# A change to a kernel

A Trainium2 kernel in Tile. Each change is traced through the code before it is run; then its result is given, and at the end why.

## The inputs

From the reference program:

~~~python
kernel_name = 'mk_xattn_ffn_d2_seqx_r4_8e1316'
~~~

The reference program's inputs, by name, type and shape:

~~~text
x: float32 [16, 112, 256]
ctx_1024: float32 [16, 375, 256]
mask_1x1xSxS2_ff0: float32 [1, 1, 112, 375]
mask_BxS_bk1: bool [16, 112]
L0_xattn_wq: float32 [256, 256]
L0_xattn_wk: float32 [256, 256]
L0_xattn_wv: float32 [256, 256]
L0_xattn_wo: float32 [256, 256]
L0_ffn_wr: float32 [8, 256]
L0_ffn_w1: float32 [8, 256, 1024]
L0_ffn_b1: float32 [8, 1024]
L0_ffn_w2: float32 [8, 1024, 256]
L0_ffn_b2: float32 [8, 256]
L1_ffn_gate_w: float32 [256, 8]
L1_ffn_w1: float32 [8, 256, 1024]
L1_ffn_w2: float32 [8, 1024, 256]
L1_ffn_w3: float32 [8, 256, 1024]
~~~

## The kernel

This version passes the check below. Parts that the changes do not touch are left out, as marked.

~~~python
from contextlib import ExitStack
import concourse.bass as bass
import concourse.tile as tile
from concourse import mybir
from concourse.masks import make_identity
from concourse._compat import with_exitstack
F32 = mybir.dt.float32
I32 = mybir.dt.int32
U32 = mybir.dt.uint32
U8 = mybir.dt.uint8
AF = mybir.ActivationFunctionType
ALU = mybir.AluOpType
AX = mybir.AxisListType
PSUM = bass.MemoryType.PSUM
DRAM = bass.MemoryType.DRAM
B, S, S2, D = 16, 112, 375, 256
H, HD = 16, 16
E, F = 8, 1024
KC = D // 128
FC = F // 128
NK, KT = 3, 125
T = B * S
TOP_K = 2
CAP = max(8, int(max(1, T * TOP_K // E) * 1.25))
NJ = CAP // S
ROWS = E * CAP
FULL = T
CAP1 = 640
ST = 128
NG = 4
GROUPS = ((0, 4), (4, 4), (8, 4), (12, 2), (14, 1), (15, 1))
LOADS = ((0, 1), (1, 3), (4, 4), (8, 4), (12, 4))
W = D + 4
EPS = 1e-5
NEG_BIG = 1.0e9
BIG = 3.0e38
JITTER2 = 0.02
assert CAP == NJ * S and S2 == NK * KT and CAP1 == 5 * ST and (FULL - CAP1) % (3 * ST) == 0
@with_exitstack
def xattn_ffn_kernel(ctx: ExitStack, tc: tile.TileContext, a: dict, out: bass.AP):
    nc = tc.nc
    const = ctx.enter_context(tc.tile_pool(name="const", bufs=1))
    dram = ctx.enter_context(tc.tile_pool(name="dram", bufs=1, space=DRAM))
    wpool = ctx.enter_context(tc.tile_pool(name="wpool", bufs=2))
    small = ctx.enter_context(tc.tile_pool(name="small", bufs=2))
    ident = const.tile([128, 128], F32, name="ident")
    make_identity(nc, ident)
    ones = const.tile([S, S], F32, name="ones")
    nc.gpsimd.memset(ones, 1.0)
    before = const.tile([S, S], F32, name="before")
# ... lines 51 to 53 left out
    iota8 = const.tile([S, E], F32, name="iota8")
    nc.gpsimd.iota(iota8, pattern=[[1, E]], base=0, channel_multiplier=0, allow_small_or_imprecise_dtypes=True)
    zeros = const.tile([128, D], F32, name="zeros")
    nc.gpsimd.memset(zeros, 0.0)
    empty = const.tile([S, NJ, W - D], F32, name="empty")
    nc.gpsimd.memset(empty, 0.0)
    nc.gpsimd.iota(
        empty[:, :, W - D - 1], pattern=[[S, NJ]], base=T, channel_multiplier=1, allow_small_or_imprecise_dtypes=True
    )
    numbers = const.tile([S, B], F32, name="numbers")
    nc.gpsimd.iota(numbers, pattern=[[S, B]], base=0, channel_multiplier=1, allow_small_or_imprecise_dtypes=True)
    xg = dram.tile([ROWS + E * T, W], F32, name="xg")
    xd = dram.tile([T + CAP, D], F32, name="xd")
    xg1 = dram.tile([E * FULL, D], F32, name="xg1")
    yg1 = dram.tile([E * FULL, D], F32, name="yg1")
    x = const.tile([S, B, D], F32, name="x")
    dest = const.tile([S, B, TOP_K], I32, name="dest")
    macc = const.tile([S, B + 1, E], F32, name="macc")
    nc.gpsimd.memset(macc[:, 0, :], 0.0)
    bias1 = const.tile([S, B], F32, name="bias1")
    wrT = const.tile([128, KC, E], F32, name="wrT")
    gw = const.tile([128, KC, E], F32, name="gw")
    b1T = const.tile([128, E, FC], F32, name="b1T")
    mults = const.tile([S, B, TOP_K], F32, name="mults")
    dest1 = const.tile([S, B, TOP_K], I32, name="dest1")
    macc1 = const.tile([S, B + 1, E], F32, name="macc1")
    nc.gpsimd.memset(macc1[:, 0, :], 0.0)
    most = const.tile([1, 1], I32, name="most")
    def w_in(src, e, name, pool=wpool):
        t = pool.tile([128, KC, F], F32, tag="w", name=f"{name}_{e}")
        nc.sync.dma_start(out=t, in_=src[e].rearrange("(k p) f -> p k f", p=128))
        return t
    def w_out(src, e, name, pool=wpool):
        t = pool.tile([128, FC, D], F32, tag="w", name=f"{name}_{e}")
        nc.sync.dma_start(out=t, in_=src[e].rearrange("(k p) d -> p k d", p=128))
        return t
    def of_group(n, shape, name, dtype=F32):
        return small.tile([S, 4, *shape], dtype, tag=name, name=name, bufs=3)[:, :n]
    def stats(mv, j, xt):
        st = small.tile([S, 6], F32, tag="st", name="st")
        nc.vector.bn_stats(out=st, in_=xt)
        nc.vector.bn_aggr(out=mv[:, j, :], in_=st)
    def rstd_of(mv, n, pool=False):
        v = small.tile([S, n], F32, tag=f"var{n}", name="var")
        nc.vector.tensor_scalar(v, mv[:, :, 1], EPS, None, ALU.add)
        r = small.tile([S, n], F32, tag=f"rstd{n}", name="rstd", bufs=4)
        nc.vector.tensor_scalar(r.bitcast(I32), v.bitcast(I32), 1, None, ALU.arith_shift_right)
        nc.vector.tensor_scalar(r.bitcast(I32), r.bitcast(I32), -1.0, float(0x5F3759DF), ALU.mult, ALU.add)
        t = small.tile([S, n], F32, tag=f"newton{n}", name="newton")
        if pool:
            for _ in range(3):
                nc.gpsimd.tensor_tensor(t, r, r, ALU.mult)
                nc.gpsimd.tensor_tensor(t, t, v, ALU.mult)
                nc.gpsimd.tensor_scalar(t, t, -0.5, 1.5, ALU.mult, ALU.add)
                nc.gpsimd.tensor_tensor(r, r, t, ALU.mult)
            return r
        nc.vector.tensor_scalar(v, v, -0.5, None, ALU.mult)
        for _ in range(3):
            if n == 1:
                nc.vector.scalar_tensor_tensor(t, r, r, v, ALU.mult, ALU.mult)
            else:
                nc.vector.tensor_tensor(t, r, r, ALU.mult)
                nc.vector.tensor_tensor(t, t, v, ALU.mult)
            nc.vector.scalar_tensor_tensor(r, t, 1.5, r, ALU.add, ALU.mult)
        return r
    def normed(pool, mv, rstd, j, xt, tag, bufs=2):
        xn = pool.tile([S, W], F32, tag=tag, name=tag, bufs=bufs)
        nc.vector.tensor_scalar(xn[:, :D], xt, mv[:, j, 0:1], rstd[:, j : j + 1], ALU.subtract, ALU.mult)
        return xn
    def transposed(psum, tag, dst, src):
        ps = psum.tile([128, KC, S], F32, tag=tag, name="ps_t")
        for k in range(KC):
            nc.tensor.transpose(ps[:, k, :], src[:, k * 128 : (k + 1) * 128], ident[:S, :S])
        nc.scalar.copy(dst, ps)
    def top2(lg, n):
        srt = of_group(n, [8], "srt")
        ind = of_group(n, [8], "ind", U32)
# ... lines 131 to 133 left out
        num = of_group(n, [TOP_K], "num")
        nc.vector.tensor_copy(num, ind[:, :, 0:TOP_K])
        oh = of_group(n, [TOP_K, E], "oh")
        full = [S, n, TOP_K, E]
# ... lines 138 to 143 left out
        return srt, num, oh
    def choices(acc, t0, oh, n):
        m = of_group(n, [E], "m")
        nc.vector.tensor_tensor(m, oh[:, :, 0, :], oh[:, :, 1, :], ALU.add)
        for j in range(n):
            nc.vector.tensor_tensor(acc[:, t0 + j + 1, :], acc[:, t0 + j, :], m[:, j, :], ALU.add)
        return m
    def places(psum, tag, acc, t0, oh, m, n):
        psp = psum.tile([S, n, E], F32, tag=tag, name="ps_p")
        nc.tensor.matmul(psp, before, m, start=True, stop=False)
        nc.tensor.matmul(psp, ones, acc[:, t0 : t0 + n, :], start=False, stop=True)
        pr = of_group(n, [TOP_K, E], "pr")
        nc.vector.tensor_tensor(pr, oh, psp.unsqueeze(2).to_broadcast([S, n, TOP_K, E]), ALU.mult)
        pos = of_group(n, [TOP_K], "pos")
        nc.vector.tensor_reduce(pos, pr, AX.X, ALU.add)
        return pos
    scattered = {"xg": [], "xg1": []}
    def scatter(name, slots, rows, src):
        inst = nc.gpsimd.indirect_dma_start(
            out=slots[:, :], out_offset=bass.IndirectOffsetOnAxis(ap=rows, axis=0), in_=src, in_offset=None
        ).ins
        if scattered[name]:
            tc.declare_no_dep(inst, group=name, reason="other rows")
        tc.add_to_no_dep_group(name, inst)
        scattered[name].append(inst)
    def after_scatters(name, load):
        wait_for(load.ins, scattered[name])
    def wait_for(inst, others):
        for other in others:
            tc.add_manual_dep(
                inst, other.name,
                mybir.DependencyInfo(mybir.DependencyClass.Sync, mybir.DependencyReason.DATA), reason="order",
            )
    def add_to_tokens(name, e, total, token, y, added):
        inst = nc.gpsimd.indirect_dma_start(
            out=total[:, :], out_offset=bass.IndirectOffsetOnAxis(ap=token, axis=0), in_=y, in_offset=None,
            compute_op=ALU.add,
        ).ins
        group = f"{name}{e}"
        if added[-1]:
            tc.declare_no_dep(inst, group=group, reason="other rows")
        tc.add_to_no_dep_group(group, inst)
        wait_for(inst, added[-2])
        added[-1].append(inst)
    cstack = ExitStack()
    cpool = cstack.enter_context(tc.tile_pool(name="cpool", bufs=1))
    c_nat = [cpool.tile([KT, NK, D], F32, name=f"c_{b}") for b in range(B)]
    c_T = [cpool.tile([128, KC, S2], F32, name=f"cT_{b}") for b in range(B)]
    with tc.tile_pool(name="aw", bufs=1) as aw, tc.tile_pool(name="ap", bufs=2) as ap, tc.tile_pool(
        name="ps_sc", bufs=4, space=PSUM
    ) as ps_sc, tc.tile_pool(name="ps_t", bufs=3, space=PSUM) as ps_t, tc.tile_pool(
        name="ps_av", bufs=1, space=PSUM
    ) as ps_av:
        wq = aw.tile([128, KC, D], F32, name="wq")
        wk = aw.tile([128, KC, D], F32, name="wk")
        wv = aw.tile([128, KC, D], F32, name="wv")
        wo = aw.tile([128, KC, D], F32, name="wo")
        nmask = aw.tile([S, S2], F32, name="nmask")
        mrow = aw.tile([B, S], U8, name="mrow")
        wr_nat = ap.tile([E, D], F32, tag="xn2", name="wr_nat", bufs=6)
        b1_nat = ap.tile([E * FC, 128], F32, tag="xT", name="b1_nat", bufs=1)
        vs = [aw.tile([KT, NK, H, 2 * HD], F32, name=f"v_{i}") for i in range(2)]
        par = aw.tile([128, 2], F32, name="par")
        def load_c(b):
            nc.sync.dma_start(out=c_nat[b], in_=a["ctx_1024"][b].rearrange("(c p) d -> p c d", p=KT))
        def load_x(b0, n):
            nc.sync.dma_start(out=x[:, b0 : b0 + n, :], in_=a["x"][b0 : b0 + n].rearrange("b s d -> s b d"))
        def load_w(q, t, n):
            q.dma_start(out=t, in_=a[f"L0_xattn_{n}"].rearrange("(k p) f -> p k f", p=128))
# ... lines 213 to 248 left out
        based = [
            nc.sync.dma_start(
                out=xd[T : T + CAP, :].rearrange("(j p) d -> p j d", p=S),
                in_=zeros[:S].unsqueeze(1).to_broadcast([S, NJ, D]),
            ).ins
        ]
        w1_next, w2_next = w_in(a["L0_ffn_w1"], 0, "w1"), w_out(a["L0_ffn_w2"], 0, "w2")
        for slots in (xg1, yg1):
            for e in range(E):
                nc.sync.dma_start(
                    out=slots[e * FULL : (e + 1) * FULL, :].rearrange("(p r) d -> p r d", p=128),
                    in_=zeros.unsqueeze(1).to_broadcast([128, FULL // 128, D]),
                )
        for v in vs:
            nc.gpsimd.memset(v, 1.0)
        band = ap.tile([128, 2, 4, HD], F32, tag="raw", name="band", bufs=1)
        nc.vector.tensor_copy(band, ident.rearrange("q (i p d) -> q p i d", i=4, p=2))
        nc.vector.tensor_reduce(par, band.rearrange("q p i d -> q p (i d)"), AX.X, ALU.add)
        nc.vector.tensor_scalar(par, par, -1.0 / HD**0.5, None, ALU.mult)
        QB = 2
        group_of = {b: g for g, (t0, n) in enumerate(GROUPS) for b in range(t0, t0 + n)}
        qTs, kTs, avs, raws, oTs, xTs, xn1, xn2, lgs, routed, turned = ({} for _ in range(11))
        def bank(name):
            return ps_t.tile([128, 512], F32, tag="t", name=name)
        def context_T(b):
            for k in range(KC):
                ps = bank("ps_c")
                for c in range(NK):
                    nc.tensor.transpose(
                        ps[:, c * KT : (c + 1) * KT], c_nat[b][:, c, k * 128 : (k + 1) * 128], ident[:KT, :KT]
                    )
                if k:
                    nc.vector.tensor_copy(c_T[b][:, k, :], ps[:, :S2])
                else:
                    nc.scalar.copy(c_T[b][:, k, :], ps[:, :S2])
        def key_T(b, c):
            if c == 0:
                kTs[b] = ap.tile([128, KC, S2], F32, tag="kT", name="kT")
            ps = bank("ps_k")
            for k in range(KC):
                nc.tensor.matmul(
                    ps[:, :S2], wk[:, k, c * 128 : (c + 1) * 128], c_T[b][:, k, :], start=(k == 0), stop=(k == KC - 1)
                )
            nc.scalar.copy(kTs[b][:, c, :], ps[:, :S2])
# ... lines 293 to 307 left out
        def layer_norm1(g):
            mv = small.tile([S, QB, 2], F32, tag="mv1", name="mv1")
            for j in range(QB):
                stats(mv, j, x[:, g * QB + j, :])
            xn1[g] = mv, rstd_of(mv, QB, True)
        def normed1(g):
            mv, rstd = xn1[g]
            xn1[g] = [normed(ap, mv, rstd, j, x[:, g * QB + j, :], "xn") for j in range(QB)]
        def query_n(g):
            xnT = ap.tile([128, KC, QB * S], F32, tag="xnT", name="xnT", bufs=1)
            ps = bank("ps_x")
            for j, xn in enumerate(xn1.pop(g)):
                for k in range(KC):
                    o = (k * QB + j) * S
                    nc.tensor.transpose(ps[:, o : o + S], xn[:, k * 128 : (k + 1) * 128], ident[:S, :S])
            nc.scalar.copy(xnT, ps[:, : KC * QB * S].rearrange("p (k s) -> p k s", k=KC))
            qTs[g] = xnT
        def query_T(g):
            xnT = qTs[g]
            qT = qTs[g] = ap.tile([128, 2, KC, QB * S], F32, tag="qT", name="qT")
# ... lines 328 to 337 left out
        def queries_first(b):
            raw = raws.pop(b)
            ps = bank("ps_r")
            for n in range(NG):
                nc.tensor.transpose(ps[:S, n * 128 : (n + 1) * 128], raw[:, n, :], ident)
            src = ps[:S, :].rearrange("s (n i w) -> s n i w", n=NG, i=4)
            rs = small.tile([S, NG, 4, 1], F32, tag="rs", name="rs")
            nc.vector.reciprocal(rs, src[:, :, :, HD : HD + 1])
            o = ap.tile([S, NG, 4, HD], F32, tag="o", name="o", bufs=1)
            nc.vector.tensor_tensor(o, src[:, :, :, 0:HD], rs.to_broadcast([S, NG, 4, HD]), ALU.mult)
            raws[b] = o
        def heads_first(b):
            o = raws.pop(b).rearrange("s n i d -> s (n i d)")
            oTs[b] = ap.tile([128, KC, S], F32, tag="oT", name="oT", bufs=1)
            ps = bank("ps_u")
            for k in range(KC):
                nc.tensor.transpose(ps[:, k * S : (k + 1) * S], o[:, k * 128 : (k + 1) * 128], ident[:S, :S])
            nc.scalar.copy(oTs[b], ps[:, : KC * S].rearrange("p (k s) -> p k s", k=KC))
        def output(b):
            oT = oTs.pop(b)
            ps = bank("ps_o")
            for k in range(KC):
                nc.tensor.matmul(ps[:S, :D], oT[:, k, :], wo[:, k, :], start=(k == 0), stop=(k == KC - 1))
            nc.vector.tensor_tensor(x[:, b, :], ps[:S, :D], x[:, b, :], ALU.add)
            based.append(nc.sync.dma_start(out=xd[b * S : (b + 1) * S, :], in_=x[:, b, :]).ins)
            mv = small.tile([S, 1, 2], F32, tag="mv2", name="mv2")
            stats(mv, 0, x[:, b, :])
            xn2[b] = mv, rstd_of(mv, 1, b + 1 < B)
        def normed2(b):
            mv, rstd = xn2[b]
            xn2[b] = normed(ap, mv, rstd, 0, x[:, b, :], "xn2", 6)
        def routing_T(b):
            xTs[b] = ap.tile([128, KC, S], F32, tag="xT", name="xT", bufs=1)
            ps = bank("ps_xT")
            for k in range(KC):
                nc.tensor.transpose(ps[:, k * S : (k + 1) * S], xn2[b][:, k * 128 : (k + 1) * 128], ident[:S, :S])
            nc.scalar.copy(xTs[b], ps[:, : KC * S].rearrange("p (k s) -> p k s", k=KC))
        def logits(b):
            g = group_of[b]
            t0, n = GROUPS[g]
            if b == t0:
                lgs[g] = of_group(n, [E], "lg")
            xT = xTs.pop(b)
            ps = bank("ps_l")
            for k in range(KC):
                nc.tensor.matmul(ps[:S, :E], xT[:, k, :], wrT[:, k, :], start=(k == 0), stop=(k == KC - 1))
            nc.vector.tensor_copy(lgs[g][:, b - t0, :], ps[:S, :E])
# ... lines 385 to 402 left out
        def route_b(g):
            t0, n = GROUPS[g]
            num, oh, m = routed.pop(g)
            pos = places(ps_t, "t", macc, t0, oh, m, n)
            row = of_group(n, [TOP_K], "row")
            nc.vector.scalar_tensor_tensor(row, num, float(CAP), pos, ALU.mult, ALU.add)
            over = of_group(n, [TOP_K], "over")
            nc.vector.tensor_scalar(over, num, float(T - CAP), float(ROWS), ALU.mult, ALU.add)
            nc.vector.scalar_tensor_tensor(over, pos, float(CAP), over, ALU.is_ge, ALU.mult)
            nc.vector.tensor_tensor(dest[:, t0 : t0 + n, :], row, over, ALU.add)
            for j in range(n):
                for k in range(TOP_K):
                    scatter("xg", xg, dest[:, t0 + j, k : k + 1], xn2[t0 + j])
        def scores(k):
            b, n = divmod(k, NG)
            c, p = n // 2, n % 2
            qT, kT = qTs[b // QB], kTs[b]
            q0 = (b % QB) * S
            ps = []
            for i in range(4):
                r = slice(32 * i, 32 * i + 32)
                t = ps_sc.tile([S, S2], F32, tag="sc", name="ps_s")
                nc.tensor.matmul(t, qT[r, p, c, q0 : q0 + S], kT[r, c, :], start=True, stop=True)
                ps.append(t)
            return ps, small.tile([S, 4], F32, tag="nmx", name="nmx"), []
        def least(got, i):
            ps, nmx, ss = got
            s = ap.tile([S, S2], F32, tag="s", name="s", bufs=8)
            nc.vector.tensor_tensor_reduce(
                out=s, in0=ps[i], in1=nmask, scale=1.0, scalar=BIG, op0=ALU.add, op1=ALU.min,
                accum_out=nmx[:, i : i + 1],
            )
            ss.append(s)
        def exps(got, i):
            nc.scalar.activation(got[2][i], got[2][i], AF.Exp, bias=got[1][:, i : i + 1], scale=-1.0)
        def turn(k, got, c):
            pt = bank("ps_at")
            for i, s in enumerate(got[2]):
                nc.tensor.transpose(pt[:KT, i * S : (i + 1) * S], s[:, c * KT : (c + 1) * KT], ident[:S, :S])
            aT = ap.tile([KT, 4, S], F32, tag="aT", name="aT", bufs=4)
            src = pt[:KT, : 4 * S].rearrange("k (i s) -> k i s", i=4)
            if c == 1:
                nc.vector.tensor_copy(aT, src)
            else:
                nc.scalar.copy(aT, src)
            turned[k, c] = aT
        def weigh(k, c):
            b, n = divmod(k, NG)
            aT = turned.pop((k, c))
            if b not in avs:
                avs[b] = ps_av.tile([128, NG, S], F32, tag="av", name="av")
# ... lines 454 to 462 left out
            if n == NG - 1 and c == NK - 1:
                raws[b] = ap.tile([128, NG, S], F32, tag="raw", name="raw", bufs=1)
                nc.scalar.copy(raws[b], avs.pop(b))
        def small_T():
            mrow_f = ap.tile([B, S], F32, tag="raw", name="mrow_f", bufs=1)
# ... lines 468 to 478 left out
        STEPS = NG * B
        beside = {}
        def put(step, place, f, *args):
            beside.setdefault((step, place), []).append((f, args))
        for b in range(B):
# ... lines 484 to 502 left out
        for g, (t0, n) in enumerate(GROUPS):
# ... lines 504 to 521 left out
                def place(i):
                    for f, args in beside.get((step, i), ()):
                        f(*args)
# ... lines 525 to 554 left out
    HALVES = ((0, 3), (3, 2))
    with tc.tile_pool(name="fp", bufs=2) as fp, tc.tile_pool(name="fw", bufs=2) as fw, tc.tile_pool(name="ps_ft", bufs=2, space=PSUM) as ps_ft, tc.tile_pool(
        name="ps_fh", bufs=3, space=PSUM
    ) as ps_fh, tc.tile_pool(name="ps_fy", bufs=2, space=PSUM) as ps_fy:
        def load_slots(e):
            t = fp.tile([S, NJ, W], F32, tag="xs", name="xs")
            load = nc.sync.dma_start(
                out=t, in_=xg[e * CAP : (e + 1) * CAP, :].rearrange("(j p) d -> p j d", p=S)
            )
            after_scatters("xg", load)
            b2 = fp.tile([S, D], F32, tag="b2", name="b2")
            nc.sync.dma_start(out=b2, in_=a["L0_ffn_b2"][e : e + 1, :].to_broadcast([S, D]))
            return t, b2
        def weights_of(xs, e):
            gate = fp.tile([S, NJ], F32, tag="gate", name="gate", bufs=3)
            nc.vector.scalar_tensor_tensor(gate, xs[:, :, D + 2], float(e), xs[:, :, D + 1], ALU.is_equal, ALU.mult)
            nc.vector.tensor_tensor(gate, gate, xs[:, :, D], ALU.add)
            token = fp.tile([S, NJ], I32, tag="token", name="token", bufs=3)
            nc.vector.tensor_copy(token, xs[:, :, D + 3])
            return gate, token
        def hidden0(xsT, w1, e, half):
            j0, nj = HALVES[half]
            hT = fp.tile([128, FC, 3 * S], F32, tag="hT", name="hT")
            for f in range(FC):
                ps = ps_fh.tile([128, 3 * S], F32, tag="h", name="ps_h")
# ... lines 580 to 592 left out
        def result0(e, hT, w2, b2, half, gate, token):
# ... lines 594 to 596 left out
            for j in range(nj):
                ps = ps_fy.tile([S, D], F32, tag="y", name="ps_y")
# ... lines 599 to 602 left out
                y = fp.tile([S, D], F32, tag="y", name="y", bufs=4)
# ... lines 604 to 606 left out
        nxt = load_slots(0)
        pending = None
        for e in range(E):
# ... lines 610 to 616 left out
            xsT = fp.tile([128, KC, CAP], F32, tag="xsT", name="xsT")
            for j in range(NJ):
                ps = ps_ft.tile([128, KC, S], F32, tag="t", name="ps_t")
# ... lines 620 to 628 left out
    with tc.tile_pool(name="bp", bufs=2) as bp, tc.tile_pool(name="ps_bs", bufs=2, space=PSUM) as ps_bs, tc.tile_pool(
        name="ps_bt", bufs=3, space=PSUM
    ) as ps_bt, tc.tile_pool(name="ps_bo", bufs=2, space=PSUM) as ps_bo, tc.tile_pool(
        name="ps_bl", bufs=1, space=PSUM
    ) as ps_bl:
        for t0, n in LOADS:
            load = nc.sync.dma_start(
                out=x[:, t0 : t0 + n, :], in_=xd[t0 * S : (t0 + n) * S, :].rearrange("(b s) d -> s b d", s=S)
            )
            wait_for(load.ins, added[-1])
        mv3s, norm3, xn3, qTs, ss, aTs, pos_ = ({} for _ in range(7))
        mv4s, norm4, xn4, xT4, psl, chosen = ({} for _ in range(6))
        group_of = {b: g for g, (t0, n) in enumerate(GROUPS) for b in range(t0, t0 + n)}
        load_of = {b: i for i, (t0, n) in enumerate(LOADS) for b in range(t0, t0 + n)}
        lg = bp.tile([S, B, E], F32, name="lg_all", bufs=1)
        srt = bp.tile([S, B, 8], F32, name="srt_all", bufs=1)
        oh = bp.tile([S, B, TOP_K, E], F32, name="oh_all", bufs=1)
        def scaled(mv, n, pool, name):
            rstd = rstd_of(mv, n, pool)
            shift = bp.tile([S, n], F32, tag=f"{name}{n}", name=name, bufs=3)
            nc.vector.scalar_tensor_tensor(shift, mv[:, :, 0], -1.0, rstd, ALU.mult, ALU.mult)
            return rstd, shift
        def rows(at, j, b, tag, bufs):
            rstd, shift = at
            xn = bp.tile([S, D], F32, tag=tag, name=tag, bufs=bufs)
            nc.scalar.activation(xn, x[:, b, :], AF.Identity, bias=shift[:, j : j + 1], scale=rstd[:, j : j + 1])
            return xn
        def stats3(b):
            i = load_of[b]
            t0, n = LOADS[i]
            if b == t0:
                mv3s[i] = bp.tile([S, n, 2], F32, tag=f"mv3{n}", name="mv3")
            stats(mv3s[i], b - t0, x[:, b, :])
            if b == t0 + n - 1:
                norm3[i] = scaled(mv3s.pop(i), n, t0 > 1, "shift3")
        def normed3(b):
            i = load_of[b]
            xn3[b] = rows(norm3[i], b - LOADS[i][0], b, "xn3", 3)
        def query(b):
            xn = xn3.pop(b)
            ps = ps_bt.tile([128, 512], F32, tag="t", name="ps_q")
            for k in range(KC):
                nc.tensor.transpose(ps[:, k * S : (k + 1) * S], xn[:, k * 128 : (k + 1) * 128], ident[:S, :S])
            qTs[b] = bp.tile([128, KC, S], F32, tag="qT", name="qT")
            nc.scalar.activation(
                qTs[b], ps[:, : KC * S].rearrange("p (k s) -> p k s", k=KC), AF.Copy, scale=-1.0 / D**0.5
            )
        def scores(b):
            qT = qTs.pop(b)
            ps = ps_bs.tile([S, S2], F32, tag="s", name="ps_s")
            for k in range(KC):
                nc.tensor.matmul(ps, qT[:, k, :], c_T[b][:, k, :], start=(k == 0), stop=(k == KC - 1))
            s = bp.tile([S, S2], F32, tag="s", name="s", bufs=3)
            nm = small.tile([S, 1], F32, tag="nm", name="nm", bufs=3)
            nc.vector.tensor_tensor_reduce(
                out=s, in0=ps, in1=bias1[:, b : b + 1].to_broadcast([S, S2]), scale=1.0, scalar=BIG,
                op0=ALU.add, op1=ALU.min, accum_out=nm,
            )
            ss[b] = s, nm, small.tile([S, 1], F32, tag="sm", name="sm", bufs=4)
        def exps(b):
            s, nm, sm = ss[b]
            nc.scalar.activation(s, s, AF.Exp, bias=nm, scale=-1.0, accum_out=sm)
        def turn(b):
            s, _, sm = ss.pop(b)
            ps = ps_bt.tile([128, 512], F32, tag="t", name="ps_at")
            for c in range(NK):
                nc.tensor.transpose(ps[:KT, c * S : (c + 1) * S], s[:, c * KT : (c + 1) * KT], ident[:S, :S])
            aT = bp.tile([KT, NK, S], F32, tag="aT", name="aT", bufs=3)
            nc.scalar.copy(aT, ps[:KT, : NK * S].rearrange("k (c s) -> k c s", c=NK))
            aTs[b] = aT, sm
        def weigh(b):
            aT, sm = aTs.pop(b)
            po = ps_bo.tile([S, D], F32, tag="o", name="ps_o")
            for c in range(NK):
                nc.tensor.matmul(po, aT[:, c, :], c_nat[b][:, c, :], start=(c == 0), stop=(c == NK - 1))
            pos_[b] = po, sm
        def finish(b):
            po, sm = pos_.pop(b)
            rs = small.tile([S, 1], F32, tag="rs", name="rs")
            nc.vector.reciprocal(rs, sm)
            nc.vector.scalar_tensor_tensor(x[:, b, :], po, rs, x[:, b, :], ALU.mult, ALU.add)
            g = group_of[b]
            t0, n = GROUPS[g]
            if b == t0:
                mv4s[g] = bp.tile([S, n, 2], F32, tag=f"mv4{n}", name="mv4")
            stats(mv4s[g], b - t0, x[:, b, :])
            if b == t0 + n - 1:
                norm4[g] = scaled(mv4s.pop(g), n, g == 0, "shift4")
        def normed4(b):
            g = group_of[b]
            xn4[b] = rows(norm4[g], b - GROUPS[g][0], b, "xn4", 10)
        def routing_T(b):
            ps = ps_bt.tile([128, 512], F32, tag="t", name="ps_xT")
            for k in range(KC):
                nc.tensor.transpose(ps[:, k * S : (k + 1) * S], xn4[b][:, k * 128 : (k + 1) * 128], ident[:S, :S])
            xT4[b] = bp.tile([128, KC, S], F32, tag="xT", name="xT", bufs=5)
            nc.scalar.copy(xT4[b], ps[:, : KC * S].rearrange("p (k s) -> p k s", k=KC))
        def logits(b):
            g = group_of[b]
            t0, n = GROUPS[g]
            if b == t0:
                psl[g] = ps_bl.tile([S, n, E], F32, tag="l", name="ps_l")
            xT = xT4.pop(b)
            for k in range(KC):
                nc.tensor.matmul(psl[g][:, b - t0, :], xT[:, k, :], gw[:, k, :], start=(k == 0), stop=(k == KC - 1))
            if b == t0 + n - 1:
                nc.scalar.copy(lg[:, t0 : t0 + n, :], psl.pop(g))
        def route_a(g):
            t0, n = GROUPS[g]
            t = slice(t0, t0 + n)
            ind = of_group(n, [8], "ind", U32)
            for j in range(n):
                nc.vector.max(srt[:, t0 + j, :], lg[:, t0 + j, :])
                nc.vector.max_index(ind[:, j, :], srt[:, t0 + j, :], lg[:, t0 + j, :])
            num = of_group(n, [TOP_K], "num")
            nc.vector.tensor_copy(num, ind[:, :, 0:TOP_K])
            full = [S, n, TOP_K, E]
            nc.vector.tensor_tensor(
                oh[:, t],
                iota8.unsqueeze(1).unsqueeze(1).to_broadcast(full),
                num.unsqueeze(3).to_broadcast(full),
                ALU.is_equal,
            )
            chosen[g] = num, choices(macc1, t0, oh[:, t], n)
        def route_b(g):
            t0, n = GROUPS[g]
            num, m = chosen.pop(g)
            pos = places(ps_bl, "l", macc1, t0, oh[:, t0 : t0 + n], m, n)
            nc.vector.scalar_tensor_tensor(dest1[:, t0 : t0 + n, :], num, float(FULL), pos, ALU.mult, ALU.add)
            for j in range(n):
                for k in range(TOP_K):
                    scatter("xg1", xg1, dest1[:, t0 + j, k : k + 1], xn4[t0 + j])
        def multipliers():
            full = [S, B, TOP_K, E]
            thr = srt[:, :, 0:TOP_K].unsqueeze(3).to_broadcast(full)
            ab = bp.tile([S, B, E], F32, name="ab", bufs=1)
            nc.vector.scalar_tensor_tensor(ab, lg, -1.0, lg, ALU.mult, ALU.max)
            f = bp.tile(full, F32, name="f", bufs=1)
            nc.vector.tensor_tensor(f, ab.unsqueeze(2).to_broadcast(full), thr, ALU.max)
            d = bp.tile(full, F32, name="d", bufs=1)
            nc.vector.tensor_tensor(d, thr, lg.unsqueeze(2).to_broadcast(full), ALU.subtract)
            nc.vector.scalar_tensor_tensor(f, f, JITTER2, d, ALU.mult, ALU.is_ge)
            nc.vector.tensor_tensor(f[:, :, 1, :], f[:, :, 1, :], oh[:, :, 0, :], ALU.is_gt)
            nc.vector.tensor_scalar(d, d, 0.0, None, ALU.max)
            nc.scalar.activation(d, d, AF.Exp, scale=-1.0)
            nc.vector.tensor_tensor(d, d, f, ALU.mult)
            nc.vector.tensor_reduce(mults, d, AX.X, ALU.add)
            nc.vector.reciprocal(mults, mults)
        beside = {}
        def put(step, place, f, *args):
            beside.setdefault((step, place), []).append((f, args))
        for b in range(4, B):
            put((0, 0, 1, 1, 2, 2, 3, 3, 4, 5, 6, 7)[b - 4], 1, stats3, b)
        for g, (t0, n) in enumerate(GROUPS):
# ... lines 783 to 792 left out
        with tc.manual_schedule(engines=engines):
# ... lines 794 to 800 left out
                def place(i):
                    for f, args in beside.get((step, i), ()):
                        f(*args)
# ... lines 804 to 818 left out
            pst = ps_bl.tile([S, E], F32, tag="l", name="ps_n")
# ... lines 820 to 823 left out
    with tc.tile_pool(name="gp", bufs=2) as gp, tc.tile_pool(
        name="vpool", bufs=2
    ) as vpool, tc.tile_pool(name="gw", bufs=2) as gwp, tc.tile_pool(name="ps_gh", bufs=2, space=PSUM) as ps_gh, tc.tile_pool(
        name="ps_gy", bufs=2, space=PSUM
    ) as ps_gy, tc.tile_pool(name="ps_gt", bufs=2, space=PSUM) as ps_gt:
        MAXT = 3
        def slots1(e, r0, nt):
            xs = gp.tile([ST, CAP1 // ST, D], F32, tag="xs", name="xs")
            row = e * FULL + r0
            load = nc.sync.dma_start(
                out=xs[:, :nt, :], in_=xg1[row : row + nt * ST, :].rearrange("(j p) d -> p j d", p=ST)
            )
            after_scatters("xg1", load)
            xT = gp.tile([128, KC, CAP1], F32, tag="xT", name="xT")
            for j in range(nt):
                ps = ps_gt.tile([128, KC, ST], F32, tag="t", name="ps_t")
                for k in range(KC):
                    nc.tensor.transpose(ps[:, k, :], xs[:, j, k * 128 : (k + 1) * 128], ident)
                nc.vector.tensor_copy(xT[:, :, j * ST : (j + 1) * ST], ps)
            return xT
        def hidden1(w1, w3, xT, j0, nt):
            n = nt * ST
            hT = gp.tile([128, FC, MAXT * ST], F32, tag="hT", name="hT")
            for f in range(FC):
                p1 = ps_gh.tile([128, MAXT * ST], F32, tag="h1", name="ps_h1")
                p3 = ps_gh.tile([128, MAXT * ST], F32, tag="h3", name="ps_h3")
                for w, ps in ((w1, p1), (w3, p3)):
                    for k in range(KC):
                        nc.tensor.matmul(
                            ps[:, :n],
                            w[:, k, f * 128 : (f + 1) * 128],
                            xT[:, k, j0 * ST : j0 * ST + n],
                            start=(k == 0),
                            stop=(k == KC - 1),
                        )
                si = gp.tile([128, MAXT * ST], F32, tag="si", name="si")
                nc.scalar.activation(si[:, :n], p1[:, :n], AF.Silu)
                nc.vector.tensor_tensor(hT[:, f, :n], p3[:, :n], si[:, :n], ALU.mult)
            return hT
        def result1(hT, w2, row, nt):
            y = gp.tile([ST, MAXT, D], F32, tag="y", name="y")
            for j in range(nt):
                ps = ps_gy.tile([ST, D], F32, tag="y", name="ps_y")
                for f in range(FC):
                    nc.tensor.matmul(
                        ps, hT[:, f, j * ST : (j + 1) * ST], w2[:, f, :], start=(f == 0), stop=(f == FC - 1)
                    )
                nc.vector.tensor_copy(y[:, j, :], ps)
            nc.sync.dma_start(
                out=yg1[row : row + nt * ST, :].rearrange("(j p) d -> p j d", p=ST), in_=y[:, :nt, :]
            )
        def weights1(e):
            pool = gwp if e % 2 else wpool
            w1, w3 = w_in(a["L1_ffn_w1"], e, "v1", pool), w_in(a["L1_ffn_w3"], e, "v3", pool)
            return w1, w3, w_out(a["L1_ffn_w2"], e, "v2", vpool)
        pending = None
        xT = slots1(0, 0, CAP1 // ST)
        for e in range(E):
            w1, w3, w2 = weights1(e)
            xT_next = None
            for j0, nt in ((0, 3), (3, 2)):
                hT = hidden1(w1, w3, xT, j0, nt)
                if j0 == 0 and e + 1 < E:
                    xT_next = slots1(e + 1, 0, CAP1 // ST)
                if pending is not None:
                    result1(*pending)
                pending = (hT, w2, e * FULL + j0 * ST, nt)
            xT = xT_next
        result1(*pending)
        n_most = nc.values_load(most[0:1, 0:1], min_val=0, max_val=T)
        with tc.If(n_most > CAP1):
            for e in range(E):
                w1, w3, w2 = weights1(e)
                for r0 in range(CAP1, FULL, MAXT * ST):
                    hT = hidden1(w1, w3, slots1(e, r0, MAXT), 0, MAXT)
                    result1(hT, w2, e * FULL + r0, MAXT)
        for t in range(B):
            for k in range(TOP_K):
                yt = gp.tile([S, D], F32, tag="yt", name="yt", bufs=8)
                nc.gpsimd.indirect_dma_start(
                    out=yt,
                    out_offset=None,
                    in_=yg1[:, :],
                    in_offset=bass.IndirectOffsetOnAxis(ap=dest1[:, t, k : k + 1], axis=0),
                )
                nc.vector.scalar_tensor_tensor(
                    x[:, t, :], yt, mults[:, t, k : k + 1], x[:, t, :], ALU.mult, ALU.add
                )
            nc.sync.dma_start(out=out[t], in_=x[:, t, :])
_INS = [
# ... lines 914 to 917 left out
_OUT = (B, S, D)
def kernel(**inputs):
# ... lines 920 to 924 left out
    for name in _INS:
        arr = np.ascontiguousarray(inputs[name])
        arrays[f"in_{name}"] = arr
        aps[name] = nc.dram_tensor(f"in_{name}", arr.shape, mybir.dt.from_np(arr.dtype), kind="ExternalInput").ap()
    out = nc.dram_tensor("out_0", _OUT, F32, kind="ExternalOutput").ap()
# ... lines 930 to 934 left out
~~~

## The check

Each version is built for the chip and then run in the instruction-level simulator with its race detector on. The run must end, and the outputs must be finite and agree with the reference within bounds. A version can fail by a data race, a semaphore race, a deadlock, NaN or inf, wrong values, a read of memory that it has not written, or a refusal by the build. The simulator fills memory that was never written with NaN and refuses most reads of bytes that still belong to an earlier tile. Tile gives a tile its slot at its first write; tiles of one tag take their slots in the order in which the code first writes them, while other ready work may be reordered; a deadlock over slots is found when the kernel is built.

## Change 1, to the kernel above

~~~diff
--- before.py
+++ after.py
@@ -31,6 +31,7 @@
 GROUPS = ((0, 4), (4, 4), (8, 4), (12, 2), (14, 1), (15, 1))
 LOADS = ((0, 1), (1, 3), (4, 4), (8, 4), (12, 4))
 W = D + 4
+W1 = D + 1
 EPS = 1e-5
 NEG_BIG = 1.0e9
 BIG = 3.0e38
@@ -60,12 +61,17 @@
     nc.gpsimd.iota(
         empty[:, :, W - D - 1], pattern=[[S, NJ]], base=T, channel_multiplier=1, allow_small_or_imprecise_dtypes=True
     )
+    empty1 = const.tile([128, FULL // 128], F32, name="empty1")
+    nc.gpsimd.iota(
+        empty1, pattern=[[128, FULL // 128]], base=T, channel_multiplier=1, allow_small_or_imprecise_dtypes=True
+    )
     numbers = const.tile([S, B], F32, name="numbers")
     nc.gpsimd.iota(numbers, pattern=[[S, B]], base=0, channel_multiplier=1, allow_small_or_imprecise_dtypes=True)
     xg = dram.tile([ROWS + E * T, W], F32, name="xg")
     xd = dram.tile([T + CAP, D], F32, name="xd")
-    xg1 = dram.tile([E * FULL, D], F32, name="xg1")
-    yg1 = dram.tile([E * FULL, D], F32, name="yg1")
+    xg1 = dram.tile([E * FULL, W1], F32, name="xg1")
+    yd = dram.tile([T + FULL, D], F32, name="yd")
+    mt = dram.tile([T + FULL, 4], F32, name="mt")
     x = const.tile([S, B, D], F32, name="x")
     dest = const.tile([S, B, TOP_K], I32, name="dest")
     macc = const.tile([S, B + 1, E], F32, name="macc")
@@ -74,7 +80,6 @@
     wrT = const.tile([128, KC, E], F32, name="wrT")
     gw = const.tile([128, KC, E], F32, name="gw")
     b1T = const.tile([128, E, FC], F32, name="b1T")
-    mults = const.tile([S, B, TOP_K], F32, name="mults")
     dest1 = const.tile([S, B, TOP_K], I32, name="dest1")
     macc1 = const.tile([S, B + 1, E], F32, name="macc1")
     nc.gpsimd.memset(macc1[:, 0, :], 0.0)
@@ -253,12 +258,25 @@
             ).ins
         ]
         w1_next, w2_next = w_in(a["L0_ffn_w1"], 0, "w1"), w_out(a["L0_ffn_w2"], 0, "w2")
-        for slots in (xg1, yg1):
-            for e in range(E):
-                nc.sync.dma_start(
-                    out=slots[e * FULL : (e + 1) * FULL, :].rearrange("(p r) d -> p r d", p=128),
-                    in_=zeros.unsqueeze(1).to_broadcast([128, FULL // 128, D]),
-                )
+        nc.sync.dma_start(
+            out=xg1[0:FULL, :D].rearrange("(r p) d -> p r d", p=128),
+            in_=zeros.unsqueeze(1).to_broadcast([128, FULL // 128, D]),
+        )
+        nc.sync.dma_start(
+            out=xg1[0:FULL, D:W1].rearrange("(r p) d -> p r d", p=128), in_=empty1.unsqueeze(2)
+        )
+        for e in range(1, E):
+            nc.sync.dma_start(out=xg1[e * FULL : (e + 1) * FULL, :], in_=xg1[0:FULL, :])
+        based1 = [
+            nc.sync.dma_start(
+                out=yd[T : T + FULL, :].rearrange("(r p) d -> p r d", p=128),
+                in_=zeros.unsqueeze(1).to_broadcast([128, FULL // 128, D]),
+            ).ins
+        ]
+        nc.sync.dma_start(
+            out=mt[T : T + FULL, :].rearrange("(p r) d -> p r d", p=128),
+            in_=zeros[:, : FULL // 128 * 4].rearrange("p (r d) -> p r d", d=4),
+        )
         for v in vs:
             nc.gpsimd.memset(v, 1.0)
         band = ap.tile([128, 2, 4, HD], F32, tag="raw", name="band", bufs=1)
@@ -637,21 +655,26 @@
             )
             wait_for(load.ins, added[-1])
         mv3s, norm3, xn3, qTs, ss, aTs, pos_ = ({} for _ in range(7))
-        mv4s, norm4, xn4, xT4, psl, chosen = ({} for _ in range(6))
+        mv4s, norm4, xn4, xT4, psl, ms = ({} for _ in range(6))
         group_of = {b: g for g, (t0, n) in enumerate(GROUPS) for b in range(t0, t0 + n)}
         load_of = {b: i for i, (t0, n) in enumerate(LOADS) for b in range(t0, t0 + n)}
         lg = bp.tile([S, B, E], F32, name="lg_all", bufs=1)
         srt = bp.tile([S, B, 8], F32, name="srt_all", bufs=1)
         oh = bp.tile([S, B, TOP_K, E], F32, name="oh_all", bufs=1)
+        num = bp.tile([S, B, TOP_K], F32, name="num_all", bufs=1)
         def scaled(mv, n, pool, name):
             rstd = rstd_of(mv, n, pool)
             shift = bp.tile([S, n], F32, tag=f"{name}{n}", name=name, bufs=3)
-            nc.vector.scalar_tensor_tensor(shift, mv[:, :, 0], -1.0, rstd, ALU.mult, ALU.mult)
+            if pool:
+                nc.gpsimd.tensor_tensor(shift, mv[:, :, 0], rstd, ALU.mult)
+                nc.gpsimd.tensor_scalar(shift, shift, -1.0, None, ALU.mult)
+            else:
+                nc.vector.scalar_tensor_tensor(shift, mv[:, :, 0], -1.0, rstd, ALU.mult, ALU.mult)
             return rstd, shift
         def rows(at, j, b, tag, bufs):
             rstd, shift = at
-            xn = bp.tile([S, D], F32, tag=tag, name=tag, bufs=bufs)
-            nc.scalar.activation(xn, x[:, b, :], AF.Identity, bias=shift[:, j : j + 1], scale=rstd[:, j : j + 1])
+            xn = bp.tile([S, W1], F32, tag=tag, name=tag, bufs=bufs)
+            nc.scalar.activation(xn[:, :D], x[:, b, :], AF.Identity, bias=shift[:, j : j + 1], scale=rstd[:, j : j + 1])
             return xn
         def stats3(b):
             i = load_of[b]
@@ -707,6 +730,7 @@
             rs = small.tile([S, 1], F32, tag="rs", name="rs")
             nc.vector.reciprocal(rs, sm)
             nc.vector.scalar_tensor_tensor(x[:, b, :], po, rs, x[:, b, :], ALU.mult, ALU.add)
+            based1.append(nc.sync.dma_start(out=yd[b * S : (b + 1) * S, :], in_=x[:, b, :]).ins)
             g = group_of[b]
             t0, n = GROUPS[g]
             if b == t0:
@@ -717,6 +741,7 @@
         def normed4(b):
             g = group_of[b]
             xn4[b] = rows(norm4[g], b - GROUPS[g][0], b, "xn4", 10)
+            nc.scalar.copy(xn4[b][:, D:W1], numbers[:, b : b + 1])
         def routing_T(b):
             ps = ps_bt.tile([128, 512], F32, tag="t", name="ps_xT")
             for k in range(KC):
@@ -740,21 +765,20 @@
             for j in range(n):
                 nc.vector.max(srt[:, t0 + j, :], lg[:, t0 + j, :])
                 nc.vector.max_index(ind[:, j, :], srt[:, t0 + j, :], lg[:, t0 + j, :])
-            num = of_group(n, [TOP_K], "num")
-            nc.vector.tensor_copy(num, ind[:, :, 0:TOP_K])
+            nc.vector.tensor_copy(num[:, t], ind[:, :, 0:TOP_K])
             full = [S, n, TOP_K, E]
             nc.vector.tensor_tensor(
                 oh[:, t],
                 iota8.unsqueeze(1).unsqueeze(1).to_broadcast(full),
-                num.unsqueeze(3).to_broadcast(full),
+                num[:, t].unsqueeze(3).to_broadcast(full),
                 ALU.is_equal,
             )
-            chosen[g] = num, choices(macc1, t0, oh[:, t], n)
+            ms[g] = choices(macc1, t0, oh[:, t], n)
         def route_b(g):
             t0, n = GROUPS[g]
-            num, m = chosen.pop(g)
-            pos = places(ps_bl, "l", macc1, t0, oh[:, t0 : t0 + n], m, n)
-            nc.vector.scalar_tensor_tensor(dest1[:, t0 : t0 + n, :], num, float(FULL), pos, ALU.mult, ALU.add)
+            t = slice(t0, t0 + n)
+            pos = places(ps_bl, "l", macc1, t0, oh[:, t], ms.pop(g), n)
+            nc.vector.scalar_tensor_tensor(dest1[:, t, :], num[:, t], float(FULL), pos, ALU.mult, ALU.add)
             for j in range(n):
                 for k in range(TOP_K):
                     scatter("xg1", xg1, dest1[:, t0 + j, k : k + 1], xn4[t0 + j])
@@ -772,8 +796,14 @@
             nc.vector.tensor_scalar(d, d, 0.0, None, ALU.max)
             nc.scalar.activation(d, d, AF.Exp, scale=-1.0)
             nc.vector.tensor_tensor(d, d, f, ALU.mult)
-            nc.vector.tensor_reduce(mults, d, AX.X, ALU.add)
-            nc.vector.reciprocal(mults, mults)
+            m2 = bp.tile([S, B, TOP_K], F32, name="m2", bufs=1)
+            nc.vector.tensor_reduce(m2, d, AX.X, ALU.add)
+            nc.vector.reciprocal(m2, m2)
+            info = bp.tile([S, B, 4], F32, name="info1", bufs=1)
+            nc.vector.tensor_copy(info[:, :, 0], m2[:, :, 1])
+            nc.vector.tensor_tensor(info[:, :, 1], m2[:, :, 0], m2[:, :, 1], ALU.subtract)
+            nc.vector.tensor_copy(info[:, :, 2:4], num)
+            nc.sync.dma_start(out=mt[0:T, :].rearrange("(b s) d -> s b d", s=S), in_=info)
         beside = {}
         def put(step, place, f, *args):
             beside.setdefault((step, place), []).append((f, args))
@@ -827,20 +857,35 @@
         name="ps_gy", bufs=2, space=PSUM
     ) as ps_gy, tc.tile_pool(name="ps_gt", bufs=2, space=PSUM) as ps_gt:
         MAXT = 3
-        def slots1(e, r0, nt):
-            xs = gp.tile([ST, CAP1 // ST, D], F32, tag="xs", name="xs")
+        def slots1(e, r0, nt, own=""):
+            xs = gp.tile([ST, CAP1 // ST, W1], F32, tag="xs" + own, name="xs")
             row = e * FULL + r0
             load = nc.sync.dma_start(
                 out=xs[:, :nt, :], in_=xg1[row : row + nt * ST, :].rearrange("(j p) d -> p j d", p=ST)
             )
             after_scatters("xg1", load)
-            xT = gp.tile([128, KC, CAP1], F32, tag="xT", name="xT")
+            xT = gp.tile([128, KC, CAP1], F32, tag="xT" + own, name="xT")
             for j in range(nt):
                 ps = ps_gt.tile([128, KC, ST], F32, tag="t", name="ps_t")
                 for k in range(KC):
                     nc.tensor.transpose(ps[:, k, :], xs[:, j, k * 128 : (k + 1) * 128], ident)
                 nc.vector.tensor_copy(xT[:, :, j * ST : (j + 1) * ST], ps)
-            return xT
+            token = gp.tile([ST, CAP1 // ST], I32, tag="token" + own, name="token", bufs=3)
+            nc.vector.tensor_copy(token[:, :nt], xs[:, :nt, D])
+            info = gp.tile([ST, CAP1 // ST, 4], F32, tag="info" + own, name="info")
+            for j in range(nt):
+                nc.gpsimd.indirect_dma_start(
+                    out=info[:, j, :],
+                    out_offset=None,
+                    in_=mt[:, :],
+                    in_offset=bass.IndirectOffsetOnAxis(ap=token[:, j : j + 1], axis=0),
+                )
+            gate = gp.tile([ST, CAP1 // ST], F32, tag="gate" + own, name="gate", bufs=3)
+            nc.vector.scalar_tensor_tensor(
+                gate[:, :nt], info[:, :nt, 2], float(e), info[:, :nt, 1], ALU.is_equal, ALU.mult
+            )
+            nc.vector.tensor_tensor(gate[:, :nt], gate[:, :nt], info[:, :nt, 0], ALU.add)
+            return xT, token, gate
         def hidden1(w1, w3, xT, j0, nt):
             n = nt * ST
             hT = gp.tile([128, FC, MAXT * ST], F32, tag="hT", name="hT")
@@ -860,56 +905,71 @@
                 nc.scalar.activation(si[:, :n], p1[:, :n], AF.Silu)
                 nc.vector.tensor_tensor(hT[:, f, :n], p3[:, :n], si[:, :n], ALU.mult)
             return hT
-        def result1(hT, w2, row, nt):
-            y = gp.tile([ST, MAXT, D], F32, tag="y", name="y")
+        added1 = [based1]
+        def result1(e, hT, w2, token, gate, j0, nt):
+            if e is not None and j0 == 0:
+                added1.append([])
             for j in range(nt):
                 ps = ps_gy.tile([ST, D], F32, tag="y", name="ps_y")
                 for f in range(FC):
                     nc.tensor.matmul(
                         ps, hT[:, f, j * ST : (j + 1) * ST], w2[:, f, :], start=(f == 0), stop=(f == FC - 1)
                     )
-                nc.vector.tensor_copy(y[:, j, :], ps)
-            nc.sync.dma_start(
-                out=yg1[row : row + nt * ST, :].rearrange("(j p) d -> p j d", p=ST), in_=y[:, :nt, :]
-            )
+                y = gp.tile([ST, D], F32, tag="y", name="y", bufs=4)
+                nc.vector.tensor_scalar(y, ps, gate[:, j0 + j : j0 + j + 1], None, ALU.mult)
+                at = token[:, j0 + j : j0 + j + 1]
+                if e is None:
+                    add = nc.gpsimd.indirect_dma_start(
+                        out=yd[:, :], out_offset=bass.IndirectOffsetOnAxis(ap=at, axis=0), in_=y, in_offset=None,
+                        compute_op=ALU.add,
+                    ).ins
+                    wait_for(add, added1[-1])
+                    continue
+                if e + 1 < E:
+                    add_to_tokens("yd", e, yd, at, y, added1)
+                    continue
+                total = gp.tile([ST, D], F32, tag="total", name="total", bufs=5)
+                got = nc.gpsimd.indirect_dma_start(
+                    out=total, out_offset=None, in_=yd[:, :], in_offset=bass.IndirectOffsetOnAxis(ap=at, axis=0)
+                ).ins
+                wait_for(got, added1[-2])
+                nc.vector.tensor_tensor(total, total, y, ALU.add)
+                put = nc.gpsimd.indirect_dma_start(
+                    out=out.rearrange("b s d -> (b s) d"), out_offset=bass.IndirectOffsetOnAxis(ap=at, axis=0),
+                    in_=total, in_offset=None, bounds_check=T - 1, oob_is_err=False,
+                ).ins
+                wait_for(put, copied)
         def weights1(e):
             pool = gwp if e % 2 else wpool
             w1, w3 = w_in(a["L1_ffn_w1"], e, "v1", pool), w_in(a["L1_ffn_w3"], e, "v3", pool)
             return w1, w3, w_out(a["L1_ffn_w2"], e, "v2", vpool)
+        HALVES1 = ((0, 3), (3, 2))
+        copied = []
         pending = None
-        xT = slots1(0, 0, CAP1 // ST)
+        nxt = slots1(0, 0, CAP1 // ST)
         for e in range(E):
+            if e + 1 == E:
+                result1(*pending)
+                pending = None
+                n_most = nc.values_load(most[0:1, 0:1], min_val=0, max_val=T)
+                with tc.If(n_most > CAP1):
+                    for o in range(E):
+                        w1, w3, w2 = weights1(o)
+                        for r0 in range(CAP1, FULL, MAXT * ST):
+                            xT, token, gate = slots1(o, r0, MAXT, "_o")
+                            result1(None, hidden1(w1, w3, xT, 0, MAXT), w2, token, gate, 0, MAXT)
+                copied = [nc.sync.dma_start(out=out.rearrange("b s d -> (b s) d"), in_=yd[0:T, :]).ins]
+                wait_for(copied[0], added1[-1])
             w1, w3, w2 = weights1(e)
-            xT_next = None
-            for j0, nt in ((0, 3), (3, 2)):
+            xT, token, gate = nxt
+            for j0, nt in HALVES1:
                 hT = hidden1(w1, w3, xT, j0, nt)
                 if j0 == 0 and e + 1 < E:
-                    xT_next = slots1(e + 1, 0, CAP1 // ST)
+                    nxt = slots1(e + 1, 0, CAP1 // ST)
                 if pending is not None:
                     result1(*pending)
-                pending = (hT, w2, e * FULL + j0 * ST, nt)
-            xT = xT_next
+                pending = (e, hT, w2, token, gate, j0, nt)
         result1(*pending)
-        n_most = nc.values_load(most[0:1, 0:1], min_val=0, max_val=T)
-        with tc.If(n_most > CAP1):
-            for e in range(E):
-                w1, w3, w2 = weights1(e)
-                for r0 in range(CAP1, FULL, MAXT * ST):
-                    hT = hidden1(w1, w3, slots1(e, r0, MAXT), 0, MAXT)
-                    result1(hT, w2, e * FULL + r0, MAXT)
-        for t in range(B):
-            for k in range(TOP_K):
-                yt = gp.tile([S, D], F32, tag="yt", name="yt", bufs=8)
-                nc.gpsimd.indirect_dma_start(
-                    out=yt,
-                    out_offset=None,
-                    in_=yg1[:, :],
-                    in_offset=bass.IndirectOffsetOnAxis(ap=dest1[:, t, k : k + 1], axis=0),
-                )
-                nc.vector.scalar_tensor_tensor(
-                    x[:, t, :], yt, mults[:, t, k : k + 1], x[:, t, :], ALU.mult, ALU.add
-                )
-            nc.sync.dma_start(out=out[t], in_=x[:, t, :])
 _INS = [
     "x", "ctx_1024", "mask_1x1xSxS2_ff0", "mask_BxS_bk1", "L0_xattn_wq", "L0_xattn_wk", "L0_xattn_wv", "L0_xattn_wo",
     "L0_ffn_wr", "L0_ffn_w1", "L0_ffn_b1", "L0_ffn_w2", "L0_ffn_b2", "L1_ffn_gate_w", "L1_ffn_w1", "L1_ffn_w2",
~~~

### Trace

**Step 1. Hunks in order.**
- `W1 = D + 1` = 257. It is the row width of the layer 1 slots.
- `empty1` [128, 14] is filled by iota. `xg1` becomes [14336, 257], `yg1` goes, and `yd` [3584, 256] and `mt` [3584, 4] arrive. `mults` is removed.
- Fills: `xg1` block 0 is filled from `zeros` and `empty1`, and blocks 1..7 are copied from block 0. Rows T.. of `yd` and `mt` are zeroed.
- Layer 1 routing: `num` becomes a [S, 16, 2] tile and `chosen` becomes `ms`. `shift` may run on GpSimd, and `xn` is 257 wide.
- `finish` stores x to `yd`. `normed4` writes column D.
- `multipliers` writes `m2`, `info`, and `mt[0:T]`.
- `slots1` gains an `own` tag suffix, `token`, `info` and `gate`.
- `result1` adds into `yd`, or for the last expert gathers, adds and scatters to `out`.
- The main loop moves the `If` before expert 7 and adds `copied`.

**Step 2. Fill values and shapes.** `empty1[p, r]` = 1792 + 128r + p. It goes to `xg1[0:FULL, D:W1]` viewed as `(r p) d -> p r d`, so row i holds T + i. The range is 1792..3583, and `yd` and `mt` have 3584 rows. Both sides are [128, 14, 1]. The block copies read `xg1[0:FULL, :]` after the two fills of it, a tracked read after write on one DRAM tile. Every scatter names `xg1[:, :]`, and its no-dep declaration covers only fellow scatters, so the fills stay ahead of it. The `mt` fill is 14 rows of 4 from `zeros[:, :56]`. Shapes agree.

**Step 3. Is every scattered byte written?** The source `xn4[t0 + j]` is now [112, 257]. `rows` writes `xn[:, :D]`, and `nc.scalar.copy(xn4[b][:, D:W1], numbers[:, b : b + 1])` writes the last column with S*b + s. `xn3` tiles leave column D unwritten, but `query` reads only columns 0..255. No unwritten byte is read.

**Step 4. The new GpSimd shift.** `mv[:, :, 0]`, `rstd` and `shift` are SBUF tiles, so the PSUM ban is not met. The second instruction reads what the first wrote in the same partitions. The Trainium skill's GPSIMD page makes only reads of another core's partitions unsafe between consecutive Pool instructions. The result is -mean*rstd, as before. The `engines` of `manual_schedule` are left out; added work follows its producers in code order either way.

**Step 5. Gate arithmetic.** `info` is (m1, m0 - m1, num0, num1). `gate` = (num0 == e)*(m0 - m1) + m1. First choice e gives m0 and second choice gives m1. An empty slot gathers zeros, so its gate is 0 even for e = 0, where 0 == 0 multiplies 0. `num` is complete by then, because `multipliers` already needs `lg`, `srt` and `oh` for all 16 batches; its call site is left out. The gathers read `mt[:, :]`, which Tile orders after both writes. Tokens below 2^24 convert exactly from fp32 to int32.

**Step 6. Can two adds to `yd` meet?** `added1 = [based1]`, and `based1` holds the zero fill plus 16 stores by the time `result1` first runs.
- Expert 0, j0 = 0: the list becomes [based1, []], and each add waits for all 17.
- Expert 0, j0 = 3: no append, so two more adds join the same list. Five adds touch distinct tokens, because a token picks an expert once, and pads T + i differ by row.
- Expert 3: `added[-2]` is expert 2's five adds.
- Expert 6: its second half is flushed by `result1(*pending)` at e = 7, before the `If`, so its list is complete.

The DMA page warns that accumulates on the same bytes lose updates without a semaphore wait. The `wait_for(inst, added[-2])` is that wait. The group names `yd0`.. rest on "yd"; the layer 0 call is in unseen lines.

**Step 7. The `If`.** r0 takes 640, 1024, 1408, each covering 384 rows and ending at 1792. Each add waits for `added1[-1]`, expert 6's list, and is outside any no-dep group, so Tile orders these adds among themselves. `slots1(o, ...)` passes o, so the gate tests the right expert. If `n_most` is at most 640, nothing is skipped that matters: rows past 640 are pads. With `e is None`, `added1` is not appended.

**Step 8. Last expert and `out`.** `copied` reads `yd[0:T]` after waiting for `added1[-1]`, expert 6, with the `If` adds tracked through `yd`. At e = 7, `result1` appends [], so `wait_for(got, added1[-2])` again names expert 6. `total` = yd + gated y. `put` waits for `copied`, and that name is read at call time, after reassignment. Does a pad token reach outside `out`? Tokens 1792 and up exceed `bounds_check=T - 1`, and `oob_is_err=False` drops them. For pads, `got` reads rows T.., zeroed. Distinct tokens make the five puts disjoint. Tokens not in expert 7's first 640 rows keep the copied value; its overflow adds were already in `yd`. The sum is complete.

**Step 9. Slots.** At expert e, `slots1(e + 1)` comes before the flush of e - 1. Live tokens are then e - 1, e and e + 1, and bufs=3 holds them; `gate` is the same. `xT` has e and e + 1 in two slots, since hidden1 for e - 1 is done. `hT` holds the pending one and the current one, two slots. Across the `If`, expert 7's `xs`, `xT`, `token`, `gate` stay live, yet the block uses the `_o` tags. `hT` has nothing pending there. `w2` in `vpool` has two slots and pending is None. `y` has 4 slots and `total` 5, each freed by its last reader: its own DMA, or for expert 7's `y` the add into `total`. No cycle appears.

**Step 10. Space.** Const changes by -128 for `mults` and +64 for `empty1`, so the attention phase shrinks. Phase three grows under 1 KiB, from about 173 KiB. The last phase: `gp` is about 41 KB for four `xs`/`xT` tags, 24.6 KB `hT`, 3 KB `si`, 4 KB `y`, 5 KB `total`, near 78 KB. With about 33 KB for two weight pools, 16 KB `wpool` and 26 KB const and small, it stays near 155 KB. The earlier code could not have fitted there with the 97 KB `cpool` open, so that pool is closed by then. PSUM tags are unchanged.

**Step 11. Operand rules and removed names.** `tensor_scalar(y, ps, gate[...])` has one PSUM tensor input and an SBUF pointer scalar, which is legal on VectorE. Accumulating DMAs are issued from GpSimd, as the DMA page requires. DRAM-to-DRAM copies on sync carry no cast. `yg1`, `mults` and `chosen` have no printed use left. The local `put` in `result1` shadows nothing used inside it.

**Step 12. Weighing.** No fault was found. The riskiest new access is expert 7's `put` over rows of `out` that `copied` also writes; `wait_for(put, copied)` closes it. Next is the read of `yd` after the `If`, closed by `wait_for(got, added1[-2])` and the tracked adds. The remaining doubt lies in dependency tracking across the `If` and in the unordered-looking puts to `out`. A pass is forecast.

Verdict before the run: it passes the check (chance of passing: 82 in 100).

### Result

The version passed the check.

## Why change 1 passed

A near version deadlocked:

~~~text
DeadlockException: Deadlock detected!
Tile xT_10338 (needed by I-10329, BassTileConditionalBlock from kernel.py::952) is waiting for a slot of tag 'xT' (without tag= or offset=, a tile's tag is its name) of pool 'gp' (bufs=2); only 1 of that tag's slots is held (by xT_10102), but this control-flow block can't start until as many are free as its body uses.
If the tiles on a line above must be live at the same time, raise bufs= for their tag or give some of them another tag.
  line 987, in kernel: with tile.TileContext(nc) as tc:
~~~

From that version to this one (the hunks that bear on the fault; one other is left out):

~~~diff
--- before.py
+++ after.py
@@ -858,6 +858,6 @@
     ) as ps_gy, tc.tile_pool(name="ps_gt", bufs=2, space=PSUM) as ps_gt:
         MAXT = 3
-        def slots1(e, r0, nt):
-            xs = gp.tile([ST, CAP1 // ST, W1], F32, tag="xs", name="xs")
+        def slots1(e, r0, nt, own=""):
+            xs = gp.tile([ST, CAP1 // ST, W1], F32, tag="xs" + own, name="xs")
             row = e * FULL + r0
             load = nc.sync.dma_start(
@@ -865,5 +865,5 @@
             )
             after_scatters("xg1", load)
-            xT = gp.tile([128, KC, CAP1], F32, tag="xT", name="xT")
+            xT = gp.tile([128, KC, CAP1], F32, tag="xT" + own, name="xT")
             for j in range(nt):
                 ps = ps_gt.tile([128, KC, ST], F32, tag="t", name="ps_t")
@@ -871,7 +871,7 @@
                     nc.tensor.transpose(ps[:, k, :], xs[:, j, k * 128 : (k + 1) * 128], ident)
                 nc.vector.tensor_copy(xT[:, :, j * ST : (j + 1) * ST], ps)
-            token = gp.tile([ST, CAP1 // ST], I32, tag="token", name="token", bufs=3)
+            token = gp.tile([ST, CAP1 // ST], I32, tag="token" + own, name="token", bufs=3)
             nc.vector.tensor_copy(token[:, :nt], xs[:, :nt, D])
-            info = gp.tile([ST, CAP1 // ST, 4], F32, tag="info", name="info")
+            info = gp.tile([ST, CAP1 // ST, 4], F32, tag="info" + own, name="info")
             for j in range(nt):
                 nc.gpsimd.indirect_dma_start(
@@ -881,5 +881,5 @@
                     in_offset=bass.IndirectOffsetOnAxis(ap=token[:, j : j + 1], axis=0),
                 )
-            gate = gp.tile([ST, CAP1 // ST], F32, tag="gate", name="gate", bufs=3)
+            gate = gp.tile([ST, CAP1 // ST], F32, tag="gate" + own, name="gate", bufs=3)
             nc.vector.scalar_tensor_tensor(
                 gate[:, :nt], info[:, :nt, 2], float(e), info[:, :nt, 1], ALU.is_equal, ALU.mult
@@ -954,5 +957,5 @@
                         w1, w3, w2 = weights1(o)
                         for r0 in range(CAP1, FULL, MAXT * ST):
-                            xT, token, gate = slots1(o, r0, MAXT)
+                            xT, token, gate = slots1(o, r0, MAXT, "_o")
                             result1(None, hidden1(w1, w3, xT, 0, MAXT), w2, token, gate, 0, MAXT)
                 copied = [nc.sync.dma_start(out=out.rearrange("b s d -> (b s) d"), in_=yd[0:T, :]).ins]
~~~

The weak place is the moved `tc.If(n_most > CAP1)`. `nxt = slots1(e + 1, 0, CAP1 // ST)` at e = 6 has already filled expert 7's `xT`, `token` and `gate`, and their readers come after the block.

In the near version the body drew on the same tags. It calls `slots1` 8 × 3 = 24 times, so it uses both slots of `xT`. The message states the deciding rule: the block "can't start until as many are free as its body uses", while one slot is held by `xT_10102`, in all likelihood expert 7's tile. That slot is freed only by expert 7's `hidden1`, which likely cannot go first: its weights and `hT` share tags with the body and are written later.

`slots1(o, r0, MAXT, "_o")` with `tag="xT" + own` gives the body its own slots. `token` and `gate` (bufs=3) would likely have met the same rule; the message names only `xT`. `hT` can stay shared, because `result1(*pending)` and `pending = None` stand before the block, and `y`, because each of its tiles is written and last read inside one `result1` call.

One further hunk between the two versions is not printed; by the line numbers it adds three lines between `gate` and the `If` body. The message names only the slots of `xT`, and the near version was not run, since the build stopped.

On a chip. No chip run of this version is shown, and a pass in the simulator leaves that open.

The trace in hindsight. The forecast was right, and step 9 decided it: "the block uses the `_o` tags". It did not state that the block needs all its slots free before it starts.

Step 9 has a false item: "expert 7's `xs`, `xT`, `token`, `gate` stay live". The readers of `xs` are the transposes and the `token` copy, all inside `slots1`, so only the other three are needed past the block.

The recounts hold: 17 base writes, 24 overflow calls implied by r0 = 640, 1024, 1408, and about 78 KB in `gp`.

Steps 4, 5 and 6 touched left-out lines (`engines`, the `multipliers` call site, the layer 0 groups), and step 10's 173 KiB total is an estimate. The pass settles step 12's doubt about the puts in the simulator only. Whether the run had `n_most > CAP1`, and so executed the body of the `If`, is not shown, so the doubt about tracking across it is settled only for the path that the inputs took.

To carry over. When a Tile `If` moves ahead of the use of prefetched tiles, list each tile written before it and read after it, and check that the body's use of that tag does not need the slot it holds.
